# A change to a kernel

A Trainium2 kernel in Tile for eight cores. Each change is traced through the code before it is run; then its result is given, and at the end why.

## The inputs

From the reference program:

~~~python
kernel_name = 'mk_xattn_ffn_d2_seqx_r4_18616d'
~~~

The reference program's inputs, by name, type and shape, before any split over the cores:

~~~text
x: bfloat16 [32, 100, 256]
ctx_1024: bfloat16 [32, 361, 256]
L0_xattn_Wq: bfloat16 [256, 256]
L0_xattn_bq: bfloat16 [256]
L0_xattn_Wkv: bfloat16 [256, 512]
L0_xattn_bkv: bfloat16 [512]
L0_ffn_centroids: bfloat16 [8, 256]
L0_ffn_ln_g: bfloat16 [8, 256]
L0_ffn_ln_b: bfloat16 [8, 256]
L0_ffn_w1: bfloat16 [8, 1024, 256]
L0_ffn_b1: bfloat16 [8, 1024]
L0_ffn_w2: bfloat16 [8, 256, 1024]
L0_ffn_b2: bfloat16 [8, 256]
L1_xattn_Wq: bfloat16 [256, 256]
L1_xattn_bq: bfloat16 [256]
L1_xattn_Wk: bfloat16 [256, 256]
L1_xattn_bk: bfloat16 [256]
L1_xattn_Wv: bfloat16 [256, 256]
L1_xattn_bv: bfloat16 [256]
L1_xattn_Wo: bfloat16 [256, 256]
L1_xattn_bo: bfloat16 [256]
L1_xattn_g0: bfloat16 [256]
L1_xattn_b0: bfloat16 [256]
L1_xattn_g1: bfloat16 [256]
L1_xattn_b1: bfloat16 [256]
L1_ffn_Wg: bfloat16 [8, 256]
L1_ffn_W1: bfloat16 [8, 1024, 256]
L1_ffn_b1: bfloat16 [8, 1024]
L1_ffn_Wo: bfloat16 [256, 512]
L1_ffn_bo: bfloat16 [256]
~~~

## The kernel

This version passes the check below. Parts that the changes do not touch are left out, as marked.

~~~python
import concourse.bass as bass
import concourse.tile as tile
from concourse import mybir
F32 = mybir.dt.float32
BF = mybir.dt.bfloat16
ACT = mybir.ActivationFunctionType
ALU = mybir.AluOpType
AX = mybir.AxisListType
EPS = 1e-5
NB, LQ, LK, D = 4, 100, 361, 256
T = NB * LQ
LP = 368
KT = [(0, 120), (120, 120), (240, 121)]
GROUPS = [list(range(8))]
C0, C1 = 64, 128
# ... lines 16 to 47 left out
def kernel(tc: tile.TileContext, ins: dict, outs: list) -> None:
    nc = tc.nc
    ins = {k: v[tuple(slice(None) for _ in v.shape)] for k, v in ins.items()}
    from contextlib import ExitStack
    with ExitStack() as es:
        es.enter_context(nc.allow_low_precision(reason="bf16 matmul operands"))
        cp = es.enter_context(tc.sbuf_pool(name="const", bufs=1))
        wp = es.enter_context(tc.sbuf_pool(name="work", bufs=1))
        ps_sc = es.enter_context(tc.psum_pool(name="ps_sc", bufs=2))
        ps_av = es.enter_context(tc.psum_pool(name="ps_av", bufs=1))
        ps_h = es.enter_context(tc.psum_pool(name="ps_h", bufs=2))
        ps_yt = es.enter_context(tc.psum_pool(name="ps_yt", bufs=1))
        ps_mm = es.enter_context(tc.psum_pool(name="ps_mm", bufs=2))
        setup_es = ExitStack()
        sp = setup_es.enter_context(tc.sbuf_pool(name="setup", bufs=1))
        def sc_tile(shape, dt=F32):
            return ps_sc.tile(shape, dt, tag="sc", name="sc")
        def av_tile(shape, dt=F32):
            return ps_av.tile(shape, dt, tag="av", name="av")
        def h_tile(shape, dt=F32):
            return ps_h.tile(shape, dt, tag="h", name="h")
        def yt_tile(shape, dt=F32):
            return ps_yt.tile(shape, dt, tag="yt", name="yt")
        banks = {"mm": ps_mm, "h": ps_h, "yt": ps_yt, "sc": ps_sc, "av": ps_av}
        rot = {"list": ["mm", "h", "sc", "yt", "mm", "h", "sc", "av"], "i": 0}
        def mm_tile(shape, dt=F32):
            tag = rot["list"][rot["i"] % len(rot["list"])]
            rot["i"] += 1
            return banks[tag].tile(shape, dt, tag=tag, name=tag)
        def mmul(out, lhsT, rhs, start, stop, **kw):
            nc.tensor.matmul(out, lhsT=lhsT, rhs=rhs, start=start, stop=stop, **kw)
        V, A, G = nc.vector, nc.scalar, nc.gpsimd
        def cpy(eng, out, in_):
            if eng is A:
                A.copy(out=out, in_=in_)
            else:
                eng.tensor_copy(out=out, in_=in_)
        ident = cp.tile([128, 128], BF, name="ident")
        G.memset(ident[:], 1.0)
        G.affine_select(out=ident[:], in_=ident[:], pattern=[[-1, 128]], compare_op=ALU.is_equal,
# ... lines 88 to 93 stand in the diff
        ws = cp.tile([128, 8, 2056], BF, name="ws", tag="w3A")
        w1n = ws[:, 0, 0:2048].rearrange("p (f d) -> p f d", d=256)
# ... lines 96 to 102 stand in the diff
        ctx_sb = sp.tile([128, NB, 3, D], BF, name="ctx_sb")
        def load_ctx(b):
            nc.sync.dma_start(
                out=ctx_sb[:120, b, :, :],
                in_=ins["ctx_1024"][b, 0:360, :].rearrange("(j p) d -> p j d", p=120))
        st1 = sp.tile([32, 128], BF, name="st1")
        V.memset(st1[:], 0.0)
        def rows(ap):
            return ap.flatten().rearrange("(r c) -> r c", c=128)
        A.dma_start(out=st1[2:4, :], in_=rows(ins["L0_ffn_ln_g"]))
        A.dma_start(out=st1[4:6, :], in_=rows(ins["L0_ffn_ln_b"]))
        A.dma_start(out=st1[6:14, :], in_=rows(ins["L0_ffn_b1"]))
        A.dma_start(out=st1[0:2, :], in_=rows(ins["L0_xattn_bq"]))
        load_ctx(0)
        load_ctx(1)
        nc.sync.dma_start(
            out=ctx_sb[120:121, :, 2, :],
            in_=ins["ctx_1024"][:, 360:361, :].rearrange("b o d -> o b d"))
        wq0 = sp.tile([128, 2, 256], BF, name="wq0")
        A.dma_start(out=wq0[:], in_=ins["L0_xattn_Wq"].rearrange("(k p) n -> p k n", p=128))
        wkv0 = sp.tile([128, 2, 512], BF, name="wkv0")
# ... lines 124 to 130 stand in the diff
        load_ctx(3)
        nc.sync.dma_start(out=w3n, in_=ins["L1_ffn_W1"].rearrange("o (f p) d -> p (o f) d", p=128))
        def bcast(name, ap, n, pool=cp, eng=G):
            t = pool.tile([128, n], BF, name=name)
            eng.dma_start(out=t[:], in_=ap.flatten().rearrange("(o n) -> o n", o=1).broadcast_to([128, n]))
            return t
        bv0bc = bcast("bv0bc", ins["L0_xattn_bkv"][256:512], 256, sp, nc.sync)
        nat = sp.tile([128, 2, 1536], BF, name="nat")
        l1n = {}
        for i, nm in enumerate(("Wq", "Wk", "Wv", "Wo")):
            l1n[nm] = nat[:, :, i * 256:(i + 1) * 256]
            nc.sync.dma_start(out=l1n[nm], in_=ins["L1_xattn_" + nm].rearrange("(k p) n -> p k n", p=128))
        won = nat[:, :, 1024:1536]
        nc.sync.dma_start(out=won, in_=ins["L1_ffn_Wo"].rearrange("(k p) n -> p k n", p=128))
        cen = sp.tile([16, 256], BF, name="cen")
        G.dma_start(out=cen[0:8, :], in_=ins["L0_ffn_centroids"])
        G.dma_start(out=cen[8:16, :], in_=ins["L1_ffn_Wg"])
        b2p = cp.tile([128, 4, 256], BF, name="b2p")
        for r in range(2):
            nc.sync.dma_start(
                out=b2p[r::2, :, :],
                in_=ins["L0_ffn_b2"].rearrange("(o p r) d -> o r p d", o=1, r=2)[:, r, :, :].broadcast_to([64, 4, 256]))
        bq1bc = bcast("bq1bc", ins["L1_xattn_bq"], 256, sp)
        bv1bc = bcast("bv1bc", ins["L1_xattn_bv"], 256, sp)
        bo1bc = bcast("bo1bc", ins["L1_xattn_bo"], 256)
        g0bc = bcast("g0bc", ins["L1_xattn_g0"], 256)
        b0bc = bcast("b0bc", ins["L1_xattn_b0"], 256)
        g1bc = bcast("g1bc", ins["L1_xattn_g1"], 256)
        b1bc = bcast("b1bc", ins["L1_xattn_b1"], 256)
        bofbc = bcast("bofbc", ins["L1_ffn_bo"], 256)
        m16 = cp.tile([128, 8], BF, name="m16")
        G.memset(m16[:], 1.0)
        G.affine_select(out=m16[:], in_=m16[:], pattern=[[-16, 8]], compare_op=ALU.is_ge,
                        fill=0.0, base=0, channel_multiplier=1)
        G.affine_select(out=m16[:], in_=m16[:], pattern=[[16, 8]], compare_op=ALU.is_ge,
                        fill=0.0, base=15, channel_multiplier=-1)
        m32 = cp.tile([128, 4], BF, name="m32")
        G.memset(m32[:], 1.0)
        G.affine_select(out=m32[:], in_=m32[:], pattern=[[-32, 4]], compare_op=ALU.is_ge,
                        fill=0.0, base=0, channel_multiplier=1)
        G.affine_select(out=m32[:], in_=m32[:], pattern=[[32, 4]], compare_op=ALU.is_ge,
                        fill=0.0, base=31, channel_multiplier=-1)
        m16x = sp.tile([128, 8, 200], BF, name="m16x")
# ... lines 174 to 180 stand in the diff
        ctxT = cp.tile([128, 2, NB * LP], BF, name="ctxT")
        V.memset(ctxT[:].rearrange("p k (b c) -> p k b c", c=LP)[:, :, :, LK:LP], 0.0)
        kT0 = cp.tile([128, 2, NB * LP], BF, name="kT0")
        V.memset(kT0[:].rearrange("p k (b c) -> p k b c", c=LP)[:, :, :, LK:LP], 0.0)
        kT1 = cp.tile([128, 2, NB * LP], BF, name="kT1")
        v1 = cp.tile([128, NB, 3, 8, 33], BF, name="v1")
        V.memset(kT1[:].rearrange("p k (b c) -> p k b c", c=LP)[:, :, :, LK:LP], 0.0)
        V.memset(v1[:, :, :, :, 32:33], 1.0)
        v0 = cp.tile([128, NB, 3, 16, 17], BF, name="v0")
        G.memset(v0[:, :, :, :, 16:17], 1.0)
        utri = cp.tile([128, 128], BF, name="utri")
        chk = cp.tile([100, NB, 24], F32, name="chk")
        rms = cp.tile([100, NB, 16], BF, name="rms")
        ex_n = [0]
        def next_ex():
            ex_n[0] += 1
            return exs[ex_n[0] % NEX]
        def ln_stats(src, name):
            st = wp.tile([100, 2, 6], F32, name=name + "_st", tag="st", bufs=3)
            mv = wp.tile([100, 2, 2], F32, name=name + "_mv", tag="mv", bufs=4)
            rs = wp.tile([100, 2], F32, name=name + "_rs", tag="rs", bufs=4)
            te = wp.tile([100, 2], F32, name=name + "_te", tag="te", bufs=4)
# ... lines 203 to 206 left out
            G.tensor_scalar(out=te[:], in0=mv[:, :, 1], scalar1=EPS, scalar2=None, op0=ALU.add)
            G.tensor_tensor(out=rs[:], in0=te[:], in1=neghalf[:100, :], op=ALU.pow)
# ... lines 209 to 213 left out
        def to_cT(src, name, eng):
            dst = wp.tile([128, 2, 228], BF, name=name, tag="cT", bufs=2)
# ... lines 216 to 232 left out
        def act_t(name, h, dt=F32):
            return wp.tile([100, 2, D], dt, name="%s_%d" % (name, h), tag="%s_%d" % (name, h), bufs=1)
# ... lines 235 to 280 left out
        def att0(h, qbd):
            pend = []
            def av_part(av, m, g, ex):
                for i in range(4):
                    hh = m * 8 + g * 4 + i
                    for j, (o, n) in enumerate(KT):
                        mmul(av[:, hh, :], ex[j][:n, i * 100:i * 100 + 128], v0[:n, b, j, hh, :], j == 0, j == 2)
            for bb in range(2):
                b = 2 * h + bb
                av = av_tile([128, 16, 17])
                pend = None
                for m in range(2):
                    for g in range(2):
                        ex = []
                        for j, (o, n) in enumerate(KT):
                            p = sc_tile([128, 4, 100])
                            mmul(p[:], kT0[:, m, b * LP + o:b * LP + o + 128],
                                 qbd[m][:, g * 4:(g + 1) * 4, bb * 100:(bb + 1) * 100], True, True)
                            e = next_ex()
                            A.activation(out=e[:n, 0:400], in_=p[:n, :, :].rearrange("p h q -> p (h q)"),
                                         func=ACT.Exp, scale=0.25)
                            ex.append(e)
                            if j == 1 and pend is not None:
# ... lines 304 to 309 left out
                V.reciprocal(out=rc, in_=av[:100, :, 16])
                tmp = wp.tile([100, 16, 16], F32, name="tmp0", tag="tmp0", bufs=1)
                V.tensor_tensor(out=tmp[:], in0=av[:100, :, 0:16],
                                in1=rc.unsqueeze(2).broadcast_to([100, 16, 16]), op=ALU.mult)
                V.tensor_tensor(out=x1[h][:, bb, :], in0=x1[h][:, bb, :], in1=tmp[:].rearrange("p h d -> p (h d)"),
                                op=ALU.add)
# ... lines 316 to 322 stand in the diff
        qvb = cp.tile([128, 256], F32, name="qvb")
        vecT = cp.tile([128, 24], F32, name="vecT")
        lnb = cp.tile([128, 2], BF, name="lnb")
        cc_es = ExitStack()
        cc = cc_es.enter_context(tc.collective(replica_groups=GROUPS, shared_outs=[w1A[:], w2A[:], w3D], sems=3))
        incs = []
        def bc(dst, src):
            incs.append(cc.remote_dma_broadcast_einops(dst, src, remote_sem=cc.sems[len(incs)],
                                                       repeat="R p f -> S p R f"))
# ... lines 332 to 334 left out
        p = mm_tile([128, 32], BF)
        nc.tensor.transpose(p[:], st1[:32, :], ident[:32, :32])
        V.tensor_copy(out=vecT[:], in_=p[:, 0:24])
        V.tensor_copy(out=lnb[:], in_=vecT[:, 4:6])
        for k in range(2):
            p = mm_tile([128, 1024], BF)
            for f in range(8):
                nc.tensor.transpose(p[:, f * 128:(f + 1) * 128], w1n[:, f, k * 128:(k + 1) * 128], ident[:])
            V.tensor_scalar(out=w1T[:, k * 1024:(k + 1) * 1024], in0=p[:], scalar1=vecT[:, 2 + k:3 + k],
                            scalar2=None, op0=ALU.mult)
            A.copy(out=w1u[:, k, :], in_=p[:])
        p = mm_tile([128, 8])
        for f in range(8):
            for k in range(2):
                mmul(p[:, f:f + 1], w1u[:, k, f * 128:(f + 1) * 128], lnb[:, k:k + 1], k == 0, k == 1)
        V.tensor_tensor(out=w1T[:, 2048:2056], in0=p[:], in1=vecT[:, 6:14], op=ALU.add)
        bc(w1A[:], w1T)
        for b in range(2):
            for _ in ctx_tr(b, (A, V)):
                pass
        qbd = [qproj0(0), None]
        for b in range(2):
            for _ in kproj(kT0, wkv0, 0, b, (A, V)):
                pass
            for _ in vproj(v0, wkv0, 256, 16, b, (A, V, A)):
                pass
            if b == 0:
                for h in range(2):
                    p = mm_tile([128, 4, 256], BF)
                    for f in range(4):
                        for k in range(2):
                            nc.tensor.transpose(p[:, f, k * 128:(k + 1) * 128],
                                                w2n[:, k, (h * 4 + f) * 128:(h * 4 + f + 1) * 128], ident[:])
                    V.tensor_copy(out=w2T[:, h * 4:(h + 1) * 4, :], in_=p[:])
                bc(w2A[:], ws[:, 6, 0:2048])
        ln0(1)
        add_bv0(0)
        add_bv0(1)
# ... lines 373 to 384 stand in the diff
            cc_es.close()
            for b in (2, 3):
                yield from ctx_tr(b, (V, V))
            qbd[1] = qproj0(1)
            yield 0.7
            for b in (2, 3):
                yield from kproj(kT0, wkv0, 0, b, (V, V))
                yield from vproj(v0, wkv0, 256, 16, b, (V, V, V))
            G.affine_select(out=utri[:], in_=ones_bf[:], pattern=[[1, 128]], compare_op=ALU.is_ge,
                            fill=0.0, base=0, channel_multiplier=-1)
            p = mm_tile([128, 2, 16], BF)
            for k in range(2):
                nc.tensor.transpose(p[:, k, :], cen[:16, k * 128:(k + 1) * 128], ident[:16, :16])
            V.tensor_copy(out=cenT[:], in_=p[:])
            for nm in ("Wk", "Wv", "Wq", "Wo"):
                p = mm_tile([128, 2, 256], BF)
                for k in range(2):
                    for o in range(2):
                        nc.tensor.transpose(p[:, k, o * 128:(o + 1) * 128],
                                            l1n[nm][:, o, k * 128:(k + 1) * 128], ident[:])
                V.tensor_copy(out=l1T[nm][:], in_=p[:])
                yield 0.4
            p = mm_tile([128, 4, 256], BF)
            for hb in range(4):
                for o in range(2):
                    nc.tensor.transpose(p[:, hb, o * 128:(o + 1) * 128],
                                        won[:, o, hb * 128:(hb + 1) * 128], ident[:])
            V.tensor_scalar(out=woT[:], in0=p[:], scalar1=0.5, scalar2=None, op0=ALU.mult)
            yield 0.6
            V.tensor_tensor(out=qvb[:], in0=bq1bc[:], in1=bv1bc[:], op=ALU.add)
        interleave((att0(0, qbd[0]), 8.0), (setup2(), 13.0))
# ... lines 416 to 422 stand in the diff
        G.memset(PT0[0][:, :, 200:228], 0.0)
        m32x = lp.tile([128, 4, 200], BF, name="m32x")
        G.tensor_copy(out=m32x[:], in_=m32[:].unsqueeze(2).broadcast_to([128, 4, 200]))
        iota2 = lp.tile([128, C0, 2], BF, name="iota2")
        iota1 = lp.tile([128, 128, 8], BF, name="iota1")
        G.iota(iota1[:], pattern=[[1, 128], [0, 8]], base=1, channel_multiplier=0, allow_small_or_imprecise_dtypes=True)
        G.iota(iota2[:], pattern=[[1, C0], [0, 2]], base=1, channel_multiplier=0, allow_small_or_imprecise_dtypes=True)
        x2 = [None, None]
        def rank(oh):
            rk = mm_tile([128, 2, 8])
            mmul(rk[:, 0, :], utri[:100, :], oh[:, 0, :], True, True)
            mmul(rk[:, 1, :], utri[:100, :], oh[:, 1, :], True, False)
            mmul(rk[:, 1, :], ones_bf[:100, :], oh[:, 0, :], False, True)
            return rk
        def logits(src, col):
            p = mm_tile([128, 2, 8])
            for j in range(2):
                for k in range(2):
                    mmul(p[:100, j, :], src[:, k, j * 100:(j + 1) * 100], cenT[:, k, col:col + 8], k == 0, k == 1)
            return p
        def small(shape, dt, name, bufs=2):
            return wp.tile(shape, dt, name=name, tag=name, bufs=bufs)
        busy = [False]
        def ffn0(h):
            mv, rs, te = ln_stats(x1[h], "ln1")
            y1 = act_t("yf", h)
            ln_apply(x1[h], y1, mv, rs)
            r2 = small([100, 2], F32, "r2")
            G.tensor_tensor(out=r2[:], in0=mv[:, :, 1], in1=rs[:], op=ALU.mult)
            G.tensor_tensor(out=r2[:], in0=r2[:], in1=rs[:], op=ALU.mult)
            G.tensor_scalar(out=r2[:], in0=r2[:], scalar1=EPS, scalar2=None, op0=ALU.add)
            G.tensor_tensor(out=r2[:], in0=r2[:], in1=neghalf[:100, :], op=ALU.pow)
# ... lines 455 to 464 left out
            A.activation(out=gate[:], in_=mx[:], func=ACT.Tanh, scale=0.5)
# ... lines 466 to 472 left out
            P = lp.tile([100, 2, 4, C0, 2], BF, name="P0", tag="P")
            for j in range(2):
                V.tensor_tensor(out=P[:, j], in0=iota2[:100].unsqueeze(1).broadcast_to([100, 4, C0, 2]),
                                in1=rm[:, j, :].rearrange("p (r e) -> p r e", e=2).unsqueeze(2).broadcast_to([100, 4, C0, 2]),
                                op=ALU.is_equal)
            xh = act_t("yb", h, BF)
# ... lines 479 to 481 left out
            G.tensor_tensor(out=x1[h][:], in0=x1[h][:], in1=y1[:], op=ALU.add)
            yield 1.8
            xg = lp.tile([128, 2, 8 * C0], BF, name="xg0", tag="xg")
            for m in range(2):
                p = mm_tile([128, 8 * C0])
                for j in range(2):
                    mmul(p[:], xh[:, j, m * 128:(m + 1) * 128], P[:, j].rearrange("p r c e -> p (r c e)"),
                         j == 0, j == 1)
                cpy((A, V)[m], xg[:, m, :].rearrange("p (r e c) -> p r c e", e=2, r=4),
                    p[:].rearrange("p (r c e) -> p r c e", e=2, r=4))
                yield 0.7
            p = mm_tile([128, 4, 200], BF)
            for pr in range(4):
                for j in range(2):
                    nc.tensor.transpose(p[:, pr, j * 100:(j + 1) * 100],
                                        P[:, j, pr].rearrange("p c e -> p (c e)"),
                                        ident[:100, :100])
# ... lines 499 to 505 stand in the diff
                    for fb in range(8):
                        mmul(yt[:, m, e % 4, :], w2A[:, e, fb * 256 + m * 128:fb * 256 + (m + 1) * 128],
                             hT[:, fb, :], fb == 0, fb == 7)
            def close4(q, yt):
                ys = lp.tile([128, 2, 2, C0, 2], BF, name="ys", tag="ys", bufs=2)
                for m in range(2):
                    cpy((A, V)[m], ys[:, m], yt[:, m].rearrange("p (r e) c -> p r c e", e=2))
                pt = mm_tile([128, 2, 256], BF)
                for pr in range(2):
                    for m in range(2):
                        nc.tensor.transpose(pt[:, pr, m * 128:(m + 1) * 128],
                                            ys[:, m, pr].rearrange("p c e -> p (c e)"), ident[:])
                V.tensor_tensor(out=y2[:, 2 * q:2 * q + 2, :], in0=pt[:], in1=b2p[:, 2 * q:2 * q + 2, :], op=ALU.add)
            prev = None
            yt = None
            for e in range(8):
                hp = h_tile([128, 8, C0])
                mmul(hp[:], ident[:], w1A[:, e, 2048:2056].unsqueeze(2).broadcast_to([128, 8, C0]), True, False,
                     skip_group_check=True)
                for fb in range(8):
# ... lines 526 to 536 stand in the diff
                        yt = yt_tile([128, 2, 4, C0])
                    stage2(prev[0], prev[1], yt)
                    yield 0.5
                    if prev[0] == 3:
                        close4(0, yt)
                        yield 0.6
                prev = (e, hT)
            stage2(7, prev[1], yt)
            close4(1, yt)
            yield 1.2
            x2[h] = act_t("xb", h)
            for j in range(2):
                p = mm_tile([128, 256])
                for pr in range(4):
                    mmul(p[:], PT[:, pr, j * 100:j * 100 + 128], y2[:, pr, :], pr == 0, pr == 3)
# ... lines 552 to 559 left out
        def att1(h):
            mv, rs, _ = ln_stats(x2[h], "ln2")
            yq = act_t("yb", h, BF)
# ... lines 563 to 566 left out
            qb = wp.tile([128, 2, 4, 200], BF, name="qbd1", tag="qbd", bufs=3)
            for m in range(2):
                p = mm_tile([128, 200])
                for k in range(2):
                    mmul(p[:], l1T["Wq"][:, k, m * 128:(m + 1) * 128], yqT[:, k, 0:200], k == 0, k == 1)
# ... lines 572 to 583 left out
            for bb in range(2):
# ... lines 585 to 587 left out
                def av_part(m, ex):
                    for i in range(4):
                        hh = m * 4 + i
# ... lines 591 to 628 left out
            for j in range(2):
# ... lines 630 to 632 left out
                tmp = wp.tile([100, 256], F32, name="tmp2", tag="tmp0", bufs=1)
# ... lines 634 to 638 left out
            x3[h] = act_t("yf", h)
            ln_apply(O2, x3[h], mv, rs)
            V.tensor_tensor(out=x3[h][:], in0=x3[h][:], in1=bc2(g1bc), op=ALU.mult)
            G.tensor_tensor(out=x2[h][:], in0=x2[h][:], in1=bc2(b1bc), op=ALU.add)
            V.tensor_tensor(out=x3[h][:], in0=x3[h][:], in1=x2[h][:], op=ALU.add)
            yield 4.5
        ob = cp.tile([100, NB, D], BF, name="ob")
        fl_all = cp.tile([1, 8, 8], F32, name="fl_all")
        fl = cp.tile([1, 8], F32, name="fl")
        def make_flag():
            t2 = small([100, NB * 24], F32, "ck_a", 1)
# ... lines 650 to 654 left out
            t3 = small([100, NB, 16], F32, "ck_b", 1)
            V.tensor_scalar(out=t3[:, :, 0:8], in0=rms[:, :, 0:8], scalar1=float(C0), scalar2=None, op0=ALU.is_le)
            V.tensor_scalar(out=t3[:, :, 8:16], in0=rms[:, :, 8:16], scalar1=float(C1), scalar2=None, op0=ALU.is_le)
            V.tensor_reduce(out=bad[:, 1:2], in_=t3[:].rearrange("p b c -> p (b c)"), axis=AX.X, op=ALU.add)
            V.tensor_scalar(out=t3[:], in0=rms[:], scalar1=0.0, scalar2=None, op0=ALU.is_gt)
            V.tensor_reduce(out=bad[:, 2:3], in_=t3[:].rearrange("p b c -> p (b c)"), axis=AX.X, op=ALU.add)
            V.tensor_scalar(out=bad[:, 0:1], in0=bad[:, 0:1], scalar1=float(NB * 24), scalar2=None, op0=ALU.not_equal)
            V.tensor_scalar(out=bad[:, 1:2], in0=bad[:, 1:2], scalar1=float(NB * 16), scalar2=None, op0=ALU.not_equal)
            V.tensor_scalar(out=bad[:, 2:3], in0=bad[:, 2:3], scalar1=float(NB * 3), scalar2=None, op0=ALU.not_equal)
            badb = small([100, 4], BF, "ck_c", 1)
            V.tensor_copy(out=badb[:, 0:3], in_=bad[:, 0:3])
            p = mm_tile([128, 4])
# ... lines 667 to 681 stand in the diff
            gl = logits(yT, 8)
            m8 = small([100, 2, 8], F32, "m8")
            for j in range(2):
                V.max(out=m8[:, j, :], in_=gl[:100, j, :])
            mk = small([100, 2, 8], BF, "mk")
            V.tensor_tensor(out=mk[:], in0=gl[:100, :, :], in1=m8[:, :, 1:2].broadcast_to([100, 2, 8]), op=ALU.is_ge)
            ee = small([100, 2, 8], F32, "ee")
            V.tensor_tensor(out=ee[:], in0=gl[:100, :, :], in1=m8[:, :, 0:1].broadcast_to([100, 2, 8]),
# ... lines 690 to 692 left out
            A.activation(out=ee[:], in_=ee[:], func=ACT.Exp)
# ... lines 694 to 700 left out
            P = lp.tile([100, 2, C1, 8], BF, name="P1", tag="P")
            for j in range(2):
                V.tensor_tensor(out=P[:, j], in0=iota1[:100, 0:C1, :],
                                in1=rm[:, j, :].unsqueeze(1).broadcast_to([100, C1, 8]), op=ALU.is_equal)
            yield 2.0
            xg = lp.tile([128, 2, 8 * C1], BF, name="xg1", tag="xg")
            for nb in range(2):
                for m in range(2):
                    p = mm_tile([128, 512])
                    for j in range(2):
                        mmul(p[:], y3b[:, j, m * 128:(m + 1) * 128],
                             P[:, j, 64 * nb:64 * nb + 64, :].rearrange("p c e -> p (c e)"), j == 0, j == 1)
                    cpy((A, V)[m], xg[:, m, :].rearrange("p (e c) -> p c e", e=8)[:, 64 * nb:64 * nb + 64, :],
# ... lines 714 to 717 left out
            G.tensor_tensor(out=ee[:], in0=ee[:], in1=mk[:], op=ALU.mult)
# ... lines 719 to 725 left out
            comb = small([100, 2, 8], BF, "comb")
            V.tensor_tensor(out=comb[:], in0=ee[:], in1=den[:].unsqueeze(2).broadcast_to([100, 2, 8]), op=ALU.mult)
            for j in range(2):
                V.tensor_tensor(out=P[:, j], in0=P[:, j], in1=comb[:, j, :].unsqueeze(1).broadcast_to([100, C1, 8]),
                                op=ALU.mult)
            yield 0.5
# ... lines 732 to 795 stand in the diff
                 (chain(att0(1, qbd[1]), ffn0(1), att1(1), ffn1(1)), 0.01),
# ... lines 797 to 815 stand in the diff
                         "exT": ("qbd", 3)}.get(name, ("s_" + name, 1))
            return wp.tile(shape, dt, name="s_" + name, tag=tag, bufs=bufs)
        fv = fl_all[:].rearrange("p r c -> p (r c)")
        ft = one([1, 1], F32, "ft")
        V.tensor_reduce(out=ft[:], in_=fv, axis=AX.X, op=ALU.max)
        fi = one([1, 1], mybir.dt.int32, "fi")
        V.tensor_copy(out=fi[:], in_=ft[:])
        rv = nc.values_load(fi[0:1, 0:1], min_val=0, max_val=1,
                            skip_runtime_bounds_check_because="the flag is a 0/1 comparison result")
        def s_stats(src):
# ... lines 826 to 829 left out
            G.tensor_scalar(out=te[:], in0=mv[:, 1:2], scalar1=EPS, scalar2=None, op0=ALU.add)
            G.tensor_tensor(out=rs[:], in0=te[:], in1=neghalf[:100, 0:1], op=ALU.pow)
# ... lines 832 to 836 left out
        def s_T(src, dt=BF, idn=None):
            dst = one([128, 2, 100], dt, "T%d" % (dt == F32))
            p = mm_tile([128, 2, 100], dt)
            for k in range(2):
                nc.tensor.transpose(p[:, k, :], src[:, k * 128:(k + 1) * 128], (idn or ident)[:100, :100])
            V.tensor_copy(out=dst[:], in_=p[:])
            return dst
        def s_heads(b, H, hd, q, mask, kT, v, scale, acc):
            per = H // 2
            for h in range(H):
                m = h // per
                qm = one([128, 100], BF, "qm")
                V.tensor_tensor(out=qm[:], in0=q[:, m, :], in1=mask[:, h % per:h % per + 1].broadcast_to([128, 100]),
# ... lines 850 to 895 left out
        def s_h(wA, e, half, rhsT):
            hp = h_tile([128, 4, 100])
            mmul(hp[:], ident[:], wA[:, e, 2048 + 4 * half:2052 + 4 * half].unsqueeze(2).broadcast_to([128, 4, 100]),
                 True, False, skip_group_check=True)
            for fb in range(4):
                f = half * 4 + fb
                for k in range(2):
                    mmul(hp[:, fb, :], wA[:, e, k * 1024 + f * 128:k * 1024 + (f + 1) * 128], rhsT[:, k, :],
                         False, fb == 3 and k == 1, skip_group_check=True)
            return hp
        def exact_path():
# ... lines 907 to 918 left out
            for b in range(NB):
                xs, yb = b0[:, 0, :], b0[:, 1, :]
# ... lines 921 to 942 left out
                for e in range(8):
                    w2e = lp.tile([128, 8, 256], BF, name="s_w2e", tag="xg")
                    nc.sync.dma_start(out=w2e[:], in_=w2S[:, e, :].rearrange("p (f d) -> p f d", d=256))
                    hT = lp.tile([128, 8, 100], BF, name="s_hT", tag="z")
                    for half in range(2):
                        hp = s_h(w1A, e, half, xhT)
                        A.activation(out=hT[:, 4 * half:4 * half + 4, :], in_=hp[:], func=ACT.Relu)
                    yp = yt_tile([100, 256])
                    for fb in range(8):
                        mmul(yp[:], hT[:, fb, :], w2e[:, fb, :], fb == 0, fb == 7)
# ... lines 953 to 955 left out
                s_ln(x2s, yb)
                yT = s_T(yb)
                q = s_q(l1T["Wq"], yT, 14)
                Os = a1[:, 0, :]
                p = mm_tile([100, 256])
                for k in range(2):
                    mmul(p[:], yT[:, k, :], l1T["Wq"][:, k, :], k == 0, k == 1)
# ... lines 963 to 968 left out
                V.tensor_copy(out=yb, in_=Ons)
                OTs = s_T(yb)
                p = mm_tile([100, 256])
                for k in range(2):
                    mmul(p[:], OTs[:, k, :], l1T["Wo"][:, k, :], k == 0, k == 1)
                o2 = a2[:, 0, :]
                V.tensor_tensor(out=o2, in0=p[:], in1=bo1bc[:100, :], op=ALU.add)
                V.scalar_tensor_tensor(out=o2, in0=o2, scalar=0.0, in1=Ons, op0=ALU.max, op1=ALU.add)
                x3s = a3[:, 0, :]
                s_ln(o2, x3s)
                V.tensor_tensor(out=x3s, in0=x3s, in1=g1bc[:100, :], op=ALU.mult)
                V.tensor_tensor(out=x3s, in0=x3s, in1=b1bc[:100, :], op=ALU.add)
                V.tensor_tensor(out=x3s, in0=x3s, in1=x2s, op=ALU.add)
# ... lines 982 to 987 stand in the diff
                l2 = one([100, 8], F32, "l2")
                V.scalar_tensor_tensor(out=l2[:], in0=oh1[:], scalar=-1e30, in1=lg[:], op0=ALU.mult, op1=ALU.add)
                _, oh2 = s_first(l2[:], rev, "b")
                V.tensor_tensor(out=oh1[:], in0=oh1[:], in1=oh2[:], op=ALU.add)
                V.tensor_tensor(out=l2[:], in0=lg[:], in1=m1[:].broadcast_to([100, 8]), op=ALU.subtract)
                A.activation(out=l2[:], in_=l2[:], func=ACT.Exp)
                ss, s2, den = one([100, 1], F32, "ss"), one([100, 1], F32, "s2"), one([100, 1], F32, "den")
                V.tensor_reduce(out=ss[:], in_=l2[:], axis=AX.X, op=ALU.add)
                V.tensor_tensor(out=l2[:], in0=l2[:], in1=oh1[:], op=ALU.mult)
                V.tensor_reduce(out=s2[:], in_=l2[:], axis=AX.X, op=ALU.add)
                V.scalar_tensor_tensor(out=den[:], in0=ss[:], scalar=1e-9, in1=s2[:], op0=ALU.mult, op1=ALU.add)
                V.reciprocal(out=den[:], in_=den[:])
# ... lines 1000 to 1022 stand in the diff
~~~

## The check

Each version is built for the chip and then run in the instruction-level simulator with its race detector on. The run must end, and the outputs must be finite and agree with the reference within bounds. A version can fail by a data race, a semaphore race, a deadlock, NaN or inf, wrong values, a read of memory that it has not written, or a refusal by the build. The simulator fills memory that was never written with NaN and refuses most reads of bytes that still belong to an earlier tile. Tile gives a tile its slot at its first write; tiles of one tag take their slots in the order in which the code first writes them, while other ready work may be reordered; a deadlock over slots is found when the kernel is built.

## Change 1, to the kernel above

~~~diff
--- before.py
+++ after.py
@@ -88,6 +88,13 @@
                         fill=0.0, base=0, channel_multiplier=1)
         neghalf = cp.tile([128, 2], F32, name="neghalf")
         G.memset(neghalf[:], -0.5)
+        negid = sp.tile([128, 128], BF, name="negid")
+        V.tensor_scalar(out=negid[:], in0=ident[:], scalar1=-1.0, scalar2=None, op0=ALU.mult)
+        last = cp.tile([1, 128], BF, name="last")
+        V.memset(last[:], 0.0)
+        V.memset(last[:, 127:128], 1.0)
+        zero = cp.tile([128, 128], BF, name="zero")
+        V.memset(zero[:], 0.0)
         ident32 = cp.tile([128, 128], F32, name="ident32")
         V.tensor_copy(out=ident32[:], in_=ident[:])
         x_sb = sp.tile([100, NB, D], BF, name="x_sb")
@@ -96,7 +103,7 @@
         w2n = ws[:, 1, 0:2048].rearrange("p (k f) -> p k f", f=1024)
         w3n = ws[:, 2, 0:2048].rearrange("p (f d) -> p f d", d=256)
         w1u = ws[:, 3, 0:2048].rearrange("p (k f) -> p k f", f=1024)
-        w1T, w3T = ws[:, 4, :], ws[:, 5, :]
+        w1T, w3T = ws[:, 4, :], ws[:, 5, 0:2048]
         w2T = ws[:, 6, 0:2048].rearrange("p (f d) -> p f d", d=256)
         nc.sync.dma_start(out=w1n, in_=ins["L0_ffn_w1"].rearrange("o (f p) d -> p (o f) d", p=128))
         nc.sync.dma_start(out=x_sb[:], in_=ins["x"].rearrange("b q d -> q b d"))
@@ -124,7 +131,8 @@
         A.dma_start(out=wkv0[:], in_=ins["L0_xattn_Wkv"].rearrange("(k p) n -> p k n", p=128))
         nc.sync.dma_start(out=w2n, in_=ins["L0_ffn_w2"].rearrange("o (k p) f -> p (o k) f", p=128))
         A.dma_start(out=st1[14:16, :], in_=rows(ins["L1_xattn_bq"]))
-        A.dma_start(out=st1[16:24, :], in_=rows(ins["L1_ffn_b1"]))
+        b3r = sp.tile([1, 1024], BF, name="b3r")
+        A.dma_start(out=b3r[:], in_=ins["L1_ffn_b1"])
         warm = cp.tile([128, 2], F32, name="warm")
         A.activation(out=warm[:], in_=neghalf[:], func=ACT.Exp)
         load_ctx(2)
@@ -174,7 +182,7 @@
         V.tensor_copy(out=m16x[:], in_=m16[:].unsqueeze(2).broadcast_to([128, 8, 200]))
         ones_bf = cp.tile([128, 128], BF, name="ones_bf")
         V.memset(ones_bf[:], 1.0)
-        NEX = 8
+        NEX = 6
         exs = [cp.tile([128, 428], BF, name="ex%d" % i) for i in range(NEX)]
         for t in exs:
             V.memset(t[:, 400:428], 0.0)
@@ -316,7 +324,7 @@
                 yield 0.8
         w1A = cp.tile([128, 8, 2056], BF, name="w1A")
         w2A = cp.tile([128, 8, 2048], BF, name="w2A")
-        w3D = nc.dram_tensor("w3D", [128, 8, 2056], BF)[:, :, :]
+        w3D = nc.dram_tensor("w3D", [128, 8, 2048], BF)[:, :, :]
         l1T = {nm: cp.tile([128, 2, 256], BF, name="t_" + nm) for nm in ("Wq", "Wk", "Wv", "Wo")}
         woT = cp.tile([128, 4, 256], BF, name="woT")
         cenT = cp.tile([128, 2, 16], F32, name="cenT")
@@ -373,12 +381,16 @@
         rot.update(list=["mm", "h", "yt", "mm", "h"], i=0)
         def setup2():
             for k in range(2):
-                p = mm_tile([128, 1024], BF)
-                for f in range(8):
-                    nc.tensor.transpose(p[:, f * 128:(f + 1) * 128], w3n[:, f, k * 128:(k + 1) * 128], ident[:])
-                V.tensor_copy(out=w3T[:, k * 1024:(k + 1) * 1024], in_=p[:])
-                yield 0.8
-            V.tensor_copy(out=w3T[:, 2048:2056], in_=vecT[:, 16:24])
+                for c in range(2):
+                    p = mm_tile([128, 512])
+                    for i in range(4):
+                        f, o = 4 * c + i, p[:, i * 128:(i + 1) * 128]
+                        mmul(o, w3n[:, f, k * 128:(k + 1) * 128], ident[:], True, False)
+                        mmul(o, w3n[:, f, 255:256].broadcast_to([128, 128]), negid[:], False, k == 0)
+                        if k == 1:
+                            mmul(o, last[:], b3r[:, f * 128:(f + 1) * 128], False, True)
+                    V.tensor_copy(out=w3T[:, k * 1024 + c * 512:k * 1024 + (c + 1) * 512], in_=p[:])
+                    yield 0.6
             bc(w3D, w3T)
             for i, dst in enumerate((w1A[:], w2A[:], w3D)):
                 cc.wait_inc(cc.sems[i], incs[i], acquire=[dst])
@@ -416,7 +428,7 @@
         rot.update(list=["mm"], i=0)
         setup_es.close()
         lp = es.enter_context(tc.sbuf_pool(name="late", bufs=1))
-        w3A = cp.tile([128, 8, 2056], BF, name="w3A", tag="w3A")
+        w3A = cp.tile([128, 8, 2048], BF, name="w3A", tag="w3A")
         for e in range(8):
             nc.sync.dma_start(out=w3A[:, e, :], in_=w3D[:, e, :])
         PT0 = [lp.tile([128, 8, 228], BF, name="PT")]
@@ -499,7 +511,8 @@
             PT = PT0[0]
             V.tensor_copy(out=PT[:, 0:4, 0:200], in_=p[:])
             yield 0.6
-            y2 = lp.tile([128, 4, 256], BF, name="y2", tag="z")
+            zt = lp.tile([128, 8, 512], BF, name="z0", tag="z")
+            y2 = zt[:, 0:2, :].rearrange("p a (b d) -> p (a b) d", d=256)
             hq = []
             def stage2(e, hT, yt):
                 for m in range(2):
@@ -526,11 +539,11 @@
                     for k in range(2):
                         mmul(hp[:, fb, :], w1A[:, e, k * 1024 + fb * 128:k * 1024 + (fb + 1) * 128],
                              xg[:, k, e * C0:(e + 1) * C0], False, fb == 7 and k == 1, skip_group_check=True)
-                hT = lp.tile([128, 8, C0], BF, name="hT", tag="hT", bufs=3)
+                hT = zt[:, 2 + e % 6, :].rearrange("p (f c) -> p f c", c=C0)
                 if e % 2:
-                    A.activation(out=hT[:], in_=hp[:], func=ACT.Relu)
+                    A.activation(out=hT, in_=hp[:], func=ACT.Relu)
                 else:
-                    V.tensor_scalar(out=hT[:], in0=hp[:], scalar1=0.0, scalar2=None, op0=ALU.max)
+                    V.tensor_scalar(out=hT, in0=hp[:], scalar1=0.0, scalar2=None, op0=ALU.max)
                 yield 0.6
                 if prev is not None:
                     if prev[0] % 4 == 0:
@@ -667,15 +680,32 @@
             mmul(p[:, 0:3], ones_bf[:100, :], badb[:, 0:3], True, True)
             V.memset(fl[:], 0.0)
             V.tensor_scalar(out=fl[:, 0:3], in0=p[0:1, 0:3], scalar1=0.0, scalar2=None, op0=ALU.is_gt)
-            state["cf"].remote_dma_broadcast_einops(fl_all[:], fl[:], remote_sem=state["cf"].sems[1],
-                                                    repeat="R p f -> S p R f")
-            state["cf"].wait_inc(state["cf"].sems[1], 16, acquire=[fl_all[:]])
+            state["fl_inc"] = state["cc"].remote_dma_broadcast_einops(
+                fl_all[:], fl[:], remote_sem=state["cc"].sems[2], repeat="R p f -> S p R f")
+        def send(h):
+            cc = state["cc"]
+            state[h] = cc.remote_dma_broadcast_einops(
+                state["oall"][:, h], ob[:, 2 * h:2 * h + 2, :].rearrange("p b d -> p (b d)"),
+                remote_sem=cc.sems[h], repeat="R p f -> S p R f")
+        def receive(h):
+            cc = state["cc"]
+            if h == 0:
+                cc.wait_inc(cc.sems[2], state["fl_inc"], acquire=[fl_all[:]])
+            cc.wait_inc(cc.sems[h], state[h], acquire=[state["oall"][:, h]])
+            if h == 0:
+                store(h)
+        def store(h):
+            o = outs[0].rearrange("(r h b) q d -> h b q r d", h=2, b=2)[h]
+            for bb in range(2):
+                (nc.sync, nc.scalar if h else nc.sync)[bb].dma_start(
+                    out=o[bb], in_=state["oall"][:, h, :, bb * 256:(bb + 1) * 256])
         def ffn1(h):
             mv, rs, _ = ln_stats(x3[h], "ln5")
             y3 = act_t("xb", h)
             ln_apply(x3[h], y3, mv, rs)
             y3b = act_t("yb", h, BF)
             A.copy(out=y3b[:], in_=y3[:])
+            G.memset(y3b[:, :, 255:256], 1.0)
             yield 3.0
             yT = to_cT32(y3, "y3T", V)
             yield 0.9
@@ -732,64 +762,76 @@
             for j in range(2):
                 V.scalar_tensor_tensor(out=x3[h][:, j, :], in0=bofbc[:100, :], scalar=cs[:, j:j + 1],
                                        in1=x3[h][:, j, :], op0=ALU.mult, op1=ALU.add)
-            z = lp.tile([128, 8, 256], BF, name="z", tag="z")
+            gz = lp.tile([128, 8, 512], BF, name="gz", tag="z")
             PT = PT0[0]
-            zt = [None]
-            def stage2(e, g):
-                if e % 2 == 0:
-                    zt[0] = yt_tile([128, 2, 256])
-                for hb in range(4):
-                    mmul(zt[0][:, e % 2, :], g[:, hb, :], woT[:, hb, :], hb == 0, hb == 3)
-                if e % 2 == 1:
-                    cpy(A, z[:, e - 1:e + 1, :], zt[0][:])
-            prev = None
+            accs = []
+            def combine(e, i, acc):
+                for c in range(2):
+                    fb = 2 * i + c
+                    mmul(acc[:, c, :], gz[:, e, fb * 128:(fb + 1) * 128], PT[:, e, 0:200], False, e == 7,
+                         skip_group_check=True)
+            def open_acc(t):
+                mmul(t[:], zero[:], PT[:, 0:2, 0:200], True, False, skip_group_check=True)
+                return t
             for e in range(8):
-                sg = lp.tile([128, 4, C1], BF, name="sg", tag="sg", bufs=2)
-                g = lp.tile([128, 4, C1], BF, name="g", tag="hT", bufs=3)
+                sg = lp.tile([128, 512], BF, name="sg", tag="sg", bufs=2)
                 for half in (1, 0):
-                    hp = h_tile([128, 4, C1])
-                    mmul(hp[:], ident[:], w3A[:, e, 2048 + 4 * half:2052 + 4 * half].unsqueeze(2).broadcast_to([128, 4, C1]),
-                         True, False, skip_group_check=True)
-                    for fb in range(4):
-                        f = half * 4 + fb
-                        for k in range(2):
-                            mmul(hp[:, fb, :], w3A[:, e, k * 1024 + f * 128:k * 1024 + (f + 1) * 128],
-                                 xg[:, k, e * C1:(e + 1) * C1], False, fb == 3 and k == 1, skip_group_check=True)
+                    hp = h_tile([128, 512])
+                    for k in range(2):
+                        mmul(hp[:], xg[:, k, e * C1:(e + 1) * C1],
+                             w3A[:, e, k * 1024 + half * 512:k * 1024 + (half + 1) * 512], k == 0, k == 1)
                     if half:
                         A.activation(out=sg[:], in_=hp[:], func=ACT.Tanh, scale=0.5)
                     else:
-                        V.scalar_tensor_tensor(out=g[:], in0=sg[:], scalar=1.0, in1=hp[:], op0=ALU.add, op1=ALU.mult)
-                    yield 0.9
-                if e in (1, 2):
-                    q = e - 1
+                        V.scalar_tensor_tensor(out=gz[:, e, :], in0=sg[:], scalar=1.0, in1=hp[:],
+                                               op0=ALU.add, op1=ALU.mult)
+                    yield 0.6
+                if e < 2:
+                    q = e
                     p = mm_tile([128, 4, 200], BF)
                     for i in range(4):
                         for j in range(2):
                             nc.tensor.transpose(p[:, i, j * 100:(j + 1) * 100], P[:, j, :, 4 * q + i], ident[:100, :100])
                     V.tensor_copy(out=PT[:, 4 * q:4 * q + 4, 0:200], in_=p[:])
                     yield 0.4
-                if prev is not None:
-                    stage2(*prev)
-                    yield 0.5
-                prev = (e, g)
-            stage2(*prev)
-            yield 0.5
+                if e == 1:
+                    accs.append(open_acc(yt_tile([128, 2, 200])))
+                    if h == 1:
+                        accs.append(open_acc(av_tile([128, 2, 200])))
+                if e >= 2:
+                    for ee_ in ((0, 1) if e == 2 else (e - 1,)):
+                        for i, acc in enumerate(accs):
+                            combine(ee_, i, acc)
+                    yield 0.3
+                if h == 1 and e == 3:
+                    receive(0)
+            for i, acc in enumerate(accs):
+                combine(7, i, acc)
+            sS = lp.tile([128, 4, 228], BF, name="sS", tag="P")
+            G.memset(sS[:, :, 200:228], 0.0)
+            A.copy(out=sS[:, 0:2, 0:200], in_=accs[0][:])
+            if h == 0:
+                accs.append(open_acc(mm_tile([128, 2, 200])))
+                for e in range(8):
+                    combine(e, 1, accs[1])
+            yield 1.0
+            V.tensor_copy(out=sS[:, 2:4, 0:200], in_=accs[1][:])
             for j in range(2):
                 p = mm_tile([128, 256])
-                for e in range(8):
-                    mmul(p[:], PT[:, e, j * 100:j * 100 + 128], z[:, e, :], e == 0, e == 7)
+                for fb in range(4):
+                    mmul(p[:], sS[:, fb, j * 100:j * 100 + 128], woT[:, fb, :], fb == 0, fb == 3)
                 V.tensor_tensor(out=ob[:, 2 * h + j, :], in0=p[:100, :], in1=x3[h][:, j, :], op=ALU.add)
-                yield 0.9
+                yield 0.6
+            send(h)
             busy[0] = False
         w2S = nc.dram_tensor("w2S", [128, 8, 2048], BF)[:, :, :]
         nc.sync.dma_start(out=w2S, in_=w2A[:])
         out_es = ExitStack()
         def open_out():
             yield 0.1
-            state["oall"] = cp.tile([100, 8, NB * D], BF, name="oall", tag="w2A")
+            state["oall"] = cp.tile([100, 2, 8, 2 * D], BF, name="oall", tag="w2A")
             state["cc"] = out_es.enter_context(
-                tc.collective(replica_groups=GROUPS, shared_outs=[state["oall"][:], fl_all[:]], sems=2))
-            state["cf"] = state["cc"]
+                tc.collective(replica_groups=GROUPS, shared_outs=[state["oall"][:], fl_all[:]], sems=3))
         state = {}
         e3 = (V, A, V)
         timeline((chain(ffn0(0), att1(0), ffn1(0)), 0.0),
@@ -797,19 +839,9 @@
                  (chain(kv1(0, e3), kv1(1, e3)), 15.0),
                  (chain(kv1(2, e3), kv1(3, e3)), 27.0),
                  (open_out(), 60.0))
-        cc, oall = state["cc"], state["oall"]
-        def send_and_store():
-            inc = cc.remote_dma_broadcast_einops(oall[:], ob[:].rearrange("p b d -> p (b d)"),
-                                                 remote_sem=cc.sems[0], repeat="R p f -> S p R f")
-            cc.wait_inc(cc.sems[0], inc, acquire=[oall[:]])
-        def store():
-            for q in range(2):
-                (nc.sync, nc.scalar)[q].dma_start(
-                    out=outs[0][16 * q:16 * q + 16, :, :].rearrange("b q d -> q b d"),
-                    in_=oall[:, 4 * q:4 * q + 4, :].rearrange("p r (b d) -> p (r b) d", b=NB))
-        send_and_store()
+        receive(1)
         out_es.close()
-        store()
+        store(1)
         pool_es.close()
         def one(shape, dt, name):
             tag, bufs = {"T0": ("cT", 2), "T1": ("cT32", 1), "q": ("qT", 2), "ex": ("tmp0", 1),
@@ -982,6 +1014,7 @@
                 y3s = a3[:, 1, :]
                 s_ln(x3s, y3s)
                 V.tensor_copy(out=yb, in_=y3s)
+                V.memset(yb[:, 255:256], 1.0)
                 y3T = s_T(yb)
                 lg = s_logits(y3s, 8)
                 m1, oh1 = s_first(lg[:], rev, "a")
@@ -1000,23 +1033,42 @@
                 V.tensor_tensor(out=s2[:], in0=s2[:], in1=den[:], op=ALU.mult)
                 V.tensor_scalar(out=l2[:], in0=l2[:], scalar1=den[:], scalar2=None, op0=ALU.mult)
                 V.scalar_tensor_tensor(out=x3s, in0=bofbc[:100, :], scalar=s2[:], in1=x3s, op0=ALU.mult, op1=ALU.add)
+                ga = act_t("xb", 1)[:].rearrange("p a b -> p (a b)")
+                V.memset(ga, 0.0)
                 for e in range(8):
-                    hb = s_h(w3A, e, 1, y3T)
-                    sg = lp.tile([128, 4, 100], BF, name="s_sg", tag="sg", bufs=2)
-                    A.activation(out=sg[:], in_=hb[:], func=ACT.Tanh, scale=0.5)
-                    ha = s_h(w3A, e, 0, y3T)
-                    g = lp.tile([128, 4, 100], BF, name="s_g", tag="hT", bufs=3)
-                    V.scalar_tensor_tensor(out=g[:], in0=sg[:], scalar=1.0, in1=ha[:], op0=ALU.add, op1=ALU.mult)
-                    zp = yt_tile([100, 256])
-                    for hb_ in range(4):
-                        mmul(zp[:], g[:, hb_, :], woT[:, hb_, :], hb_ == 0, hb_ == 3)
-                    V.scalar_tensor_tensor(out=x3s, in0=zp[:], scalar=l2[:, e:e + 1], in1=x3s,
+                    hh = []
+                    for half in (1, 0):
+                        hp = h_tile([100, 512])
+                        for k in range(2):
+                            mmul(hp[:], y3T[:, k, :], w3A[:, e, k * 1024 + half * 512:k * 1024 + (half + 1) * 512],
+                                 k == 0, k == 1)
+                        hh.append(hp)
+                    sg = lp.tile([100, 512], BF, name="s_sg", tag="sg", bufs=2)
+                    A.activation(out=sg[:], in_=hh[0][:], func=ACT.Tanh, scale=0.5)
+                    g = lp.tile([100, 512], F32, name="s_g", tag="xg")
+                    V.scalar_tensor_tensor(out=g[:], in0=sg[:], scalar=1.0, in1=hh[1][:], op0=ALU.add, op1=ALU.mult)
+                    V.scalar_tensor_tensor(out=ga, in0=g[:], scalar=l2[:, e:e + 1], in1=ga,
                                            op0=ALU.mult, op1=ALU.add)
+                gb = lp.tile([100, 512], BF, name="s_gb", tag="sg", bufs=2)
+                V.tensor_copy(out=gb[:], in_=ga)
+                gT = lp.tile([128, 4, 100], BF, name="s_gT", tag="z")
+                p = mm_tile([128, 4, 100], BF)
+                for fb in range(4):
+                    nc.tensor.transpose(p[:, fb, :], gb[:, fb * 128:(fb + 1) * 128], ident[:100, :100])
+                V.tensor_copy(out=gT[:], in_=p[:])
+                zp = yt_tile([100, 256])
+                for fb in range(4):
+                    mmul(zp[:], gT[:, fb, :], woT[:, fb, :], fb == 0, fb == 3)
+                V.tensor_tensor(out=x3s, in0=zp[:], in1=x3s, op=ALU.add)
                 V.tensor_copy(out=ob[:, b, :], in_=x3s)
         with tc.If(rv > 0):
             exact_path()
-            with tc.collective(replica_groups=GROUPS, shared_outs=[oall[:]], sems=1) as cc:
-                inc = cc.remote_dma_broadcast_einops(oall[:], ob[:].rearrange("p b d -> p (b d)"),
-                                                     remote_sem=cc.sems[0], repeat="R p f -> S p R f")
-                cc.wait_inc(cc.sems[0], inc, acquire=[oall[:]])
-            store()
+            oall = state["oall"]
+            with tc.collective(replica_groups=GROUPS, shared_outs=[oall[:]], sems=2) as cc:
+                incs = [cc.remote_dma_broadcast_einops(oall[:, h], ob[:, 2 * h:2 * h + 2, :].rearrange("p b d -> p (b d)"),
+                                                       remote_sem=cc.sems[h], repeat="R p f -> S p R f")
+                        for h in range(2)]
+                for h in range(2):
+                    cc.wait_inc(cc.sems[h], incs[h], acquire=[oall[:, h]])
+            store(0)
+            store(1)
~~~

### Trace

1. The hunks, in order:
- Constants: adds `negid` (setup pool), `last` [1,128] and `zero` [128,128] (const pool).
- `w3T` narrows to 2048 columns.
- `b3r` [1,1024] replaces the load of `st1[16:24]`.
- `NEX` 8 to 6; `w3D` and `w3A` become [128,8,2048].
- `setup2` builds `w3T` by matmuls in fp32 PSUM, [128,512] = 2048 B = one bank.
- `ffn0`: one `zt` tile, tag "z", holds `y2` and the `hT` slices; tag "hT" disappears.
- `make_flag`, `send`, `receive`, `store`: one collective, three semaphores.
- `ffn1`: column 255 set to 1, token-major hidden, accumulators in yt/av/mm, `sS` on tag "P".
- `oall` becomes [100,2,8,512]; the tail is `receive(1)`, close, `store(1)`.
- Exact path rewritten for the new `w3A`.

2. Is the bias folding right? The first matmul gives out[d,p] = W1[f*128+p, k*128+d]. The second, with lhsT `w3n[:, f, 255:256].broadcast_to([128, 128])` and rhs `negid`, subtracts W1[f*128+p, 255]. Row 255 becomes 0, and `mmul(o, last[:], b3r[...])` adds b1 to output partition 127 at k=1. That is row 255 of the weight. The activations are normalised along d, so their sum is near zero and the subtraction costs nothing if `ln_apply` is the plain normalisation its arguments suggest (its body is left out). With `G.memset(y3b[:, :, 255:256], 1.0)` the bias arrives once per gathered token. Bf16 rounding leaves a small residue only. Router logits use `y3`, not `y3b`, so they are unaffected.

3. PSUM flags in `setup2`: the four slices of one bank run one group after another. For k=0, o gets start=True, then stop at the second; for k=1, stop at the third. The start of slice i=1 clears bits over the whole bank, but slice 0 is already complete and, as the Trainium skill's PSUM page states, only bits are cleared, not data. The K=1 operands `last` and `b3r` both start at partition 0, inside the row group that the full-height matmuls also occupy. A zero column step lies in the weight-load step range the TensorE page gives. The operands are legal.

4. Who reads the old bias columns? `vecT[:, 16:24]` has no printed reader left; rows 16 to 23 of `st1` are zeroed by `V.memset(st1[:], 0.0)`, so the transpose reads written bytes. `s_h` still reads 2048 and up, but only on `w1A`, which keeps 2056. The `b3r` load needs `L1_ffn_b1` of shape [1,1024]; the layout "o (f p) d" of W1 with o=1 agrees with that.

5. Are six `exs` enough? In `att0` three belong to `pend` while two new ones (j=0, 1) are written; `av_part` of the pending trio is issued at j=1, then j=2 takes the sixth. Trip g+1 then reuses the consumed trio. An overlap of `att0(1)` with `att1(0)` through the shared counter would be a risk; lines 591 to 628 are left out, and `att0`'s weight of 8.0 against at least 14 of yields in `ffn0(0)` puts it earlier.

6. Space: "z" grows from 4096 to 8192 B, "hT" loses 3 x 1024, so late grows 1024 B. Const adds 256 + 256 and loses 1728. Setup adds 256 + 2048. Net growth is about 1 KiB on either side; the total cannot be formed. `sS` takes 4*228*2 = 1824 B within P1's 4096. `oall` is 16384 B within 32768.

7. `ffn0` slots: e=0..5 use slices 2..7, e=6 uses 2 and e=7 uses 3. Stage 2 of e=0 is issued at e=1, so slice 2 is read before e=6 writes it in code order. `y2` occupies slices 0 and 1, 4*256 elements. No overlap.

8. `ffn1` loop: `hp` is [slots,512] from `xg` lhsT. At e=0 PT slices 0..3 are written, at e=1 slices 4..7, then `open_acc` writes zero times finite PT with start=True over [128,2,200] = 1600 B. At e=2 `combine` runs for experts 0 and 1, e=3 for 2, e=7 for 6, then 7 after the loop. Each expert is added once. For h=0 the second accumulator runs all eight experts from `gz`, which keeps every expert's own slice. The shapes [128 hidden, 200] and the final `sS` with `woT` agree, and columns 200:228 are zeroed.

9. Slots: yt is held from e=1 to the copy. Does another writer form a cycle? `ffn0` shares it only behind `busy`. For h=1 av is free since `att1(1)` precedes in the chain. For h=0 one mm buffer of two is held over one yield, leaving one for the others. `sS` on "P" is first written after P's last transposes (e=1), and its last reader stands before `busy[0] = False`. No cycle appears.

10. Collective: is `state["fl_inc"]` set before `receive(0)`? No hunk adds or moves a `make_flag` call; within `ffn1` it can stand only in left-out lines before the expert loop, ahead of e==3. Semaphores: sems[2] takes only the flag, sems[0] and sems[1] only `send(0)` and `send(1)`. Each wait uses the returned increment. Does `store(0)` read early? It follows `cc.wait_inc(cc.sems[h], ..., acquire=[state["oall"][:, h]])`, and later arrivals land in `oall[:, 1]`. The output view "(r h b) q d" gives 8*2*2 = 32 batches, [100,8,256] on both sides.

11. Does `state["cc"]` exist at `send(0)`? `open_out` runs at 60.0. The visible yields give `ffn0` about 14 and `ffn1` about 24 plus hidden ones; `att1`'s are mostly left out. The chain plausibly ends near 60, and an earlier end would stop the build on a missing key. The printed lines do not decide this.

12. Exact path: `hh` holds two h tiles with two buffers, both consumed per expert. `ga` uses tag "xb_1"; whether lines 907 to 918 hold that tile is left out. `gT` and `s_g` fit their tags.

13. Weighing: no certain fault follows. The riskiest access is the early read of `oall[:, 0]`, closed by the acquire on sems[0]; the open residue is the 60.0 start of `open_out`. A pass is forecast, with a build refusal as the main alternative.

Verdict before the run: it passes the check (chance of passing: 68 in 100).

### Result

The version passed the check.

## Why change 1 passed

A near version was refused by the build:

~~~text
ValueError: Not enough space for pool "late" with 29.375 kb per partition, max_allocated=0 in MemoryType.SB. There was 28.15625 kb per partition left
Pool allocated at kernel.py:494
~~~

From that version to this one:

~~~diff
--- before.py
+++ after.py
@@ -696,9 +696,8 @@
                 store(h)
         def store(h):
-            o = outs[0].rearrange("(r h b) q d -> h q r b d", h=2, b=2)[h]
-            for q in range(2):
-                (nc.sync, nc.scalar if h else nc.sync)[q].dma_start(
-                    out=o[:, 4 * q:4 * q + 4], in_=state["oall"][:, h, 4 * q:4 * q + 4, :].rearrange(
-                        "p r (b d) -> p r b d", b=2))
+            o = outs[0].rearrange("(r h b) q d -> h b q r d", h=2, b=2)[h]
+            for bb in range(2):
+                (nc.sync, nc.scalar if h else nc.sync)[bb].dma_start(
+                    out=o[bb], in_=state["oall"][:, h, :, bb * 256:(bb + 1) * 256])
         def ffn1(h):
             mv, rs, _ = ln_stats(x3[h], "ln5")
@@ -1035,6 +1034,6 @@
                 V.tensor_scalar(out=l2[:], in0=l2[:], scalar1=den[:], scalar2=None, op0=ALU.mult)
                 V.scalar_tensor_tensor(out=x3s, in0=bofbc[:100, :], scalar=s2[:], in1=x3s, op0=ALU.mult, op1=ALU.add)
-                ga = lp.tile([100, 512], F32, name="s_ga", tag="ys", bufs=2)
-                V.memset(ga[:], 0.0)
+                ga = act_t("xb", 1)[:].rearrange("p a b -> p (a b)")
+                V.memset(ga, 0.0)
                 for e in range(8):
                     hh = []
@@ -1049,8 +1048,8 @@
                     g = lp.tile([100, 512], F32, name="s_g", tag="xg")
                     V.scalar_tensor_tensor(out=g[:], in0=sg[:], scalar=1.0, in1=hh[1][:], op0=ALU.add, op1=ALU.mult)
-                    V.scalar_tensor_tensor(out=ga[:], in0=g[:], scalar=l2[:, e:e + 1], in1=ga[:],
+                    V.scalar_tensor_tensor(out=ga, in0=g[:], scalar=l2[:, e:e + 1], in1=ga,
                                            op0=ALU.mult, op1=ALU.add)
                 gb = lp.tile([100, 512], BF, name="s_gb", tag="sg", bufs=2)
-                V.tensor_copy(out=gb[:], in_=ga[:])
+                V.tensor_copy(out=gb[:], in_=ga)
                 gT = lp.tile([128, 4, 100], BF, name="s_gT", tag="z")
                 p = mm_tile([128, 4, 100], BF)
~~~

The narrow place is space in pool `late`. Its printed tiles add up, in bytes per partition, as follows: `PT` 3648, `m32x` 1600, `iota2` 256, `iota1` 2048, tag "P" 4096, "xg" 4096, "z" 8192, "sg" 2 x 1024, "ys" 2 x 1024. The sum is 28032 B, or 27.375 KiB.

The near version put `s_ga`, [100, 512] F32, on tag "ys" with `bufs=2`. A tag's slots take its largest tile, so both "ys" slots grew from 1024 to 2048 B. That adds 2 KiB and gives exactly the message's 29.375 kb against 28.15625 kb left. Here `ga = act_t("xb", 1)[:]` reuses a 2048 B work slot of the same [100, 2, 256] F32 shape. `late` stays at 27.375 KiB, with 800 B to spare. The other lines that differ, in `store`, allocate no tile, so they do not enter this sum, and the message says nothing of them.

The change pays for its own growth. "z" adds 4096 B, and the loss of "hT" returns 3072. In `const`, `last` and `zero` add 512 B, and `NEX = 6` returns 1728. The late phase therefore ends 192 B below the kernel before the change.

The deciding rule, slots sized to a tag's largest tile, comes from the allocator and is borne out by the message. Whether a run entered the `tc.If(rv > 0)` arm is not shown. Chip behaviour: not run.

The trace in hindsight. The forecast was right. No single step decided it: the closing steps together found no certain fault, and space was left uncounted.

Step 6, "Net growth is about 1 KiB on either side", is false for the late side: 1024 + 512 - 1728 = -192 B. Only the setup side grows, by 2304 - 1216 = 1088 B.

Step 5, "at least 14 of yields", is not borne out by the printed lines, which give 13.9; left-out lines may add to that. Its 8.0 is the weight that `interleave` gives `att0(0, qbd[0])`, not a length printed for `att0(1)`. Step 11, "about 24", is false: the printed `ffn1` yields give 20.8 for h = 0.

Steps 2, 5, 9, 10, 11 and 12 leaned on left-out lines. The result settles step 11's doubt for this build: `state["cc"]` existed at `send(0)`. It also settles that the slots form no cycle.

To carry over. When a fallback path borrows an existing pool tag, multiply any growth of that tag's largest tile by its `bufs`, and weigh it against what the same change frees in the pools that are live at that time.
